# A change to a kernel

A Trainium2 kernel in raw Bass. Each change is traced through the code before it is run; then its result is given, and at the end why.

## The inputs

From the reference program:

~~~python
kernel_name = 'mk_seq_postln_d1_jaxref_r8_516b1a'
~~~

The reference program's inputs, by name, type and shape:

~~~text
L0_attn_X: float32 [8, 512, 128]
L0_attn_W_in: float32 [644, 128]
L0_attn_conv_w: float32 [384, 4]
L0_attn_conv_b: float32 [384]
L0_attn_dt_bias: float32 [4]
L0_attn_A_log: float32 [4]
L0_attn_D: float32 [4]
L0_attn_norm_w: float32 [256]
L0_attn_W_out: float32 [128, 256]
L0_ffn_w_qkv: float32 [128, 384]
L0_ffn_w_o: float32 [128, 128]
L0_ffn_g1: float32 [128]
L0_ffn_b1: float32 [128]
L0_ffn_wg: float32 [128, 8]
L0_ffn_w1: float32 [8, 128, 512]
L0_ffn_bb1: float32 [8, 512]
L0_ffn_w2: float32 [8, 512, 128]
L0_ffn_bb2: float32 [8, 128]
L0_ffn_g2: float32 [128]
L0_ffn_b2: float32 [128]
~~~

## The kernel

This version passes the check below. Parts that the changes do not touch are left out, as marked.

~~~python
import numpy as np
import concourse.bass as bass
from concourse import mybir
from contextlib import ExitStack
F32 = mybir.dt.float32
BF16 = mybir.dt.bfloat16
U32 = mybir.dt.uint32
ALU = mybir.AluOpType
ACT = mybir.ActivationFunctionType
AX = mybir.AxisListType
P = 128
BATCH, SEQ, D = 8, 512, 128
TILES = SEQ // P
EPS = 1e-5
DI, NS, MH, HD, TAPS = 256, 64, 4, 64, 4
# ... lines 16 to 19 left out
AH, DH = 16, 8
PARTS = 3
# ... lines 22 to 25 left out
SCALE = (DH ** -0.5, 1.0)
class Row:
    def __init__(self, it, p):
        self.it, self.p = it, p
    def __call__(self, per, k):
        return self.it * (2 * per) + (self.p * per + k)
# ... lines 32 to 47 left out
        self.row, self.n = row, 0
# ... lines 49 to 74 left out
        self.first = -(-nc.sbuf_base // 32) * 32
# ... lines 76 to 107 left out
def mamba_layer(nc, X, W_in, conv_w, conv_b, dt_bias, A_log, Dskip, norm_w, W_out, b2, w_qkv, x1_dram, x1b_dram, qk_parts, v_dram, qk):
    sems = []
    with ExitStack() as ctx:
# ... lines 111 to 128 left out
        ident = sb("ident", [P, P])
        ones = sb("ones", [P, P])
        upto = sb("upto", [P, P])
        after = sb("after", [P, P])
# ... lines 133 to 136 left out
        xT = sb("xT", [P, SEQ])
# ... lines 138 to 169 left out
        x1 = [sb(f"x1o{p}", [P, TILES, D]) for p in range(2)]
# ... lines 171 to 173 left out
        wqk = sb("wqk", [P, 2, DH, AH])
        x1T = sb("x1T", [P, SEQ])
        part = [[sb(f"part{n}{p}", [P, PARTS, SEQ], BF16) for p in range(2)] for n in range(2)]
        rest = [sb(f"rest{n}", [P, SEQ]) for n in range(2)]
        v = [sb(f"v_a{p}", [P, TILES, D]) for p in range(2)]
        ps = ctx.enter_context(nc.psum_tensor("psA", [P, 8, 512], F32))
        def bank(k, n=1):
            return ps[:, k:k + n, :].rearrange("p k n -> p (k n)")
        w_in_sem, proj_loaded = sem("weights_loaded"), sem("projections_loaded")
        consts = sem("constants_made")
        setup_ps = sem("setup_transposed")
        setup_sb = sem("setup_copied")
        x_in = [sem(f"x_loaded{k}") for k in range(XBUF)]
        x1_used = [sem(f"x1_stored{p}") for p in range(2)]
        b2_loaded, x1b_ready, x1b_used = sem("b2_loaded"), sem("x1b_ready"), [sem(f"x1b_stored{p}") for p in range(2)]
        xT_ps, xT_sb, conv_ps, dt_ps, z_ps = sem("xT_ps"), sem("xT_sb"), sem("conv_ps"), sem("dt_ps"), sem("z_ps")
        tap0, conv_done, silu = sem("tap0"), sem("conv_done"), sem("silu")
        c_moved, u_ready, ln_ready, a_ready = [sem(f"c_moved{p}") for p in range(2)], sem("u_ready"), sem("ln_ready"), sem("a_ready")
        xtr_ps, bctr_ps, btok_ready = sem("xtr_ps"), sem("bctr_ps"), sem("btok_ready")
        xdt_ready, dx_ready = sem("xdt_ready"), sem("dx_ready")
        cs_ps, ecs_ready = sem("cs_ps"), sem("ecs_ready")
        ra_ready, seg_ps, decay_ready, m_ready, xw_ready = sem("ra_ready"), sem("seg_ps"), sem("decay_ready"), sem("m_ready"), sem("xw_ready")
        g_ps, hn_ps, h_ready = sem("g_ps"), sem("hn_ps"), sem("h_ready")
        intra_ps, intra_read, inter_ps = sem("intra_ps"), sem("intra_read"), sem("inter_ps")
        y_ready, ss_ready, rstd_ready = sem("y_ready"), sem("ss_ready"), sem("rstd_ready")
        yT_ps, yT_sb, o_ps = sem("yT_ps"), sem("yT_sb"), sem("o_ps")
        r_ready, var_ready, rstd2_ready, x1_ready = sem("r_ready"), sem("var_ready"), sem("rstd2_ready"), sem("x1_ready")
        front_own, scan_own, tail_own, act_own, pool_own = sem("front_own"), sem("scan_own"), sem("tail_own"), sem("act_own"), sem("pool_own")
        wqkv_loaded, w_ordered = sem("wqkv_loaded"), sem("wqk_ordered")
        x1T_ps, x1T_sb, qk_ps, v_ps, v_sb = sem("x1T_ps"), sem("x1T_sb"), sem("qk_ps"), sem("v_ps"), sem("v_sb")
        first_part, rest_ready, second_part, third_part = sem("first_part"), sem("rest_ready"), sem("second_part"), sem("third_part")
        stored = [sem(f"qkv_stored{p}") for p in range(2)]
        sp_passed, pool_passed, dve_passed = sem("sp_passed_a"), sem("pool_passed_a"), sem("dve_passed_a")
        block = ctx.enter_context(nc.Block())
        x_rows = X.rearrange("b (t p) d -> b p t d", p=P)
        x1_rows = x1_dram.rearrange("b (t p) d -> b p t d", p=P)
        x1b_rows = x1b_dram.rearrange("b (t p) d -> b p t d", p=P)
# ... lines 211 to 216 stand in the diff
                pe.wait_ge(decay_ready, row(4, c - 1))
            nc.tensor.matmul(bank(4 + c % 2), after[:, :], ra[c % 2][:, :, :].rearrange("p h n -> p (h n)"),
                             start=True, stop=False)
            nc.tensor.matmul(bank(4 + c % 2).rearrange("p (h n) -> p h n", n=P), hide[:, :],
                             ident16[:, :].unsqueeze(1).broadcast_to([P, MH, P]), start=False, stop=True).then_inc(seg_ps, 1)
        def intra(pe, row, c):
# ... lines 223 to 234 stand in the diff
            ins.then_inc(intra_ps, 1)
        def first_scores(pe, *units):
            for u in units:
                if u % (NMAX // GROUPS) == 0:
# ... lines 239 to 244 stand in the diff
                qk.scores(u, 0, bank(FIRST_BANK[u]))
        def first_maxima(dve, *units):
            for u in units:
                dve.wait_ge(qk.s_ps, u + 1)
                qk.largest(u, bank(FIRST_BANK[u]))
        def turn_x1(pe, b):
            pe.wait_ge(x1_ready, b + 1)
# ... lines 252 to 276 stand in the diff
        def _(sp):
            sp.dma_start(win[:, :, :], W_in[0:PROJ - MH, :].rearrange("(c p) d -> p c d", p=P)).then_inc(proj_loaded, 16)
            sp.dma_start(win_dt[:, :], W_in[PROJ - MH:PROJ, :]).then_inc(proj_loaded, 16)
            sp.dma_start(wout[:, :], W_out).then_inc(proj_loaded, 16)
            sp.dma_start(xin[0][:, :, :], x_rows[0]).then_inc(x_in[0], 16)
            sp.dma_start(nw[:, :], norm_w.rearrange("(k p) -> p k", p=P), allow_slow_non_contiguous=True).then_inc(w_in_sem, 16)
            sp.dma_start(cw[:, :, :], conv_w.rearrange("(c p) k -> p c k", p=P)).then_inc(w_in_sem, 16)
            sp.dma_start(cb[:, :], conv_b.rearrange("(c p) -> p c", p=P), allow_slow_non_contiguous=True).then_inc(w_in_sem, 16)
            sp.dma_start(dtb[:, :], over_partitions(dt_bias)).then_inc(w_in_sem, 16)
            sp.dma_start(a_log[:, :], over_partitions(A_log)).then_inc(w_in_sem, 16)
            sp.dma_start(dskip[:, :], over_partitions(Dskip)).then_inc(w_in_sem, 16)
            sp.dma_start(xin[1][:, :, :], x_rows[1]).then_inc(x_in[1], 16)
            sp.dma_start(b2b[:, :], over_partitions(b2)).then_inc(b2_loaded, 16)
            sp.dma_start(wqkv[:, :], w_qkv).then_inc(wqkv_loaded, 16)
            sp.wait_ge(consts, 12)
            for q in range(2):
                sp.dma_start(qk.k[q][QK_ROWS:MAX_ROWS, :, :], kones[:, :].unsqueeze(1).broadcast_to([PARTS, AH, SEQ])).then_inc(qk.kones_loaded, 16)
            def store_qkv(b):
                for n in range(2):
                    sp.wait_ge(third_part, 2 * b + n + 1)
                    sp.dma_start(qk_parts[n][b].rearrange("s c n -> c s n"), part[n][b % 2][:, :, :]).then_inc(stored[b % 2], 16)
                sp.wait_ge(v_sb, b + 1)
                sp.dma_start(v_rows[b], v[b % 2][:, :, :]).then_inc(stored[b % 2], 16)
            def load_qk(b):
                sp.wait_ge(stored[b % 2], 48)
                for g in range(GROUPS):
                    for s in range(PARTS):
                        qk.load_q(sp, qk_parts[0], b, g, s)
                        qk.load_k(sp, qk_parts[1], b, g, s)
            def store_x1b(b):
                sp.wait_ge(x1b_ready, b + 1)
                sp.dma_start(x1b_rows[b], x1b[b % 2][:, :, :]).then_inc(x1b_used[b % 2], 16)
            def move_c(it, p):
                row, q = Row(it, p), p % 2
                wait_apart(sp, silu, row(3, 2), sp_passed)
# ... lines 312 to 316 left out
            def body(it, p, first, load, last):
# ... lines 318 to 323 left out
                if not first:
                    sp.wait_ge(x1_ready, before(1, 1))
                    sp.dma_start(x1_rows[it * 2 + p - 1], x1[(p - 1) % 2][:, :, :]).then_inc(x1_used[(p - 1) % 2], 16)
# ... lines 327 to 342 left out
            sp.dma_start(x1_rows[BATCH - 1], x1[1][:, :, :]).then_inc(x1_used[1], 16)
# ... lines 344 to 352 left out
        def _(pool):
            nc.gpsimd.memset(ones[:, :], 1.0).then_inc(consts, 1)
            pool.wait_ge(consts, 1)
            nc.gpsimd.affine_select(out=ident[:, :], in_=ones[:, :], compare_op=ALU.is_equal, fill=0.0, base=0,
# ... lines 357 to 382 left out
            def xw_step(row, c):
# ... lines 384 to 386 left out
                pool.wait_ge(decay_ready, row(4, c + 1))
# ... lines 388 to 406 left out
            def shift(b):
# ... lines 408 to 412 left out
                nc.gpsimd.tensor_tensor(x1b[b % 2][:, :, :], x1[b % 2][:, :, :], b2b[:, :].unsqueeze(1).broadcast_to([P, TILES, D]),
                                        ALU.add).then_inc(x1b_ready, 1)
            def split(b, n):
                pool.wait_ge(rest_ready, 2 * b + n + 1)
                nc.gpsimd.tensor_copy(part[n][b % 2][:, 1, :], rest[n][:, :]).then_inc(second_part, 1)
                pool.wait_ge(second_part, 2 * b + n + 1)
                nc.gpsimd.tensor_tensor(part[n][b % 2][:, 2, :], rest[n][:, :], part[n][b % 2][:, 1, :],
                                        ALU.subtract).then_inc(third_part, 1)
            def body(it, p, first, last):
                row, before, next_row = Row(it, p), Row(it, p - 1), Row(it, p + 1)
# ... lines 423 to 436 left out
                if not last:
                    ra_step(next_row, 0)
# ... lines 439 to 447 left out
        def _(act):
            act.wait_ge(w_in_sem, 16 * 6)
            nc.scalar.activation(a_neg[:, :], a_log[:, :], ACT.Exp).then_inc(setup_sb, 1)
            def xT_copy(b):
                act.wait_ge(xT_ps, b + 1)
                if b:
                    act.wait_ge(z_ps, b)
                nc.scalar.activation(xT[:, :], bank(x_bank(b)), ACT.Copy).then_inc(xT_sb, 1)
            def newest_tap(row, c):
                act.wait_ge(conv_ps, row(3, c + 1))
                act.wait_ge(silu, row(3, 0))
                nc.scalar.activation(acc[:, c, :], bank(6 + c % 2), ACT.Identity, bias=cb[:, c:c + 1],
                                     scale=cw[:, c, TAPS - 1:TAPS]).then_inc(tap0, 1)
            def softplus_exp(row):
                act.wait_ge(u_ready, row(3, 2))
                nc.scalar.activation(eu[:, :, :], absu[:, :, :], ACT.Exp, scale=-1.0).then_inc(ln_ready, 1)
            def softplus_ln(row):
                act.wait_ge(u_ready, row(3, 3))
                nc.scalar.activation(lnu[:, :, :], one_e[:, :, :], ACT.Ln).then_inc(ln_ready, 1)
            def silus(it, p):
                row, before, q = Row(it, p), Row(it, p - 1), p % 2
                old = not (isinstance(it, int) and it * 2 + p < 2)
                act.wait_ge(conv_done, row(3, 2))
                if old:
                    act.wait_ge(intra_ps, before(4, 0))
                nc.scalar.activation(xc[q][:, :, :], acc[:, 0:2, :], ACT.Silu).then_inc(silu, 1)
                act.wait_ge(conv_done, row(3, 3))
                if old:
                    act.wait_ge(c_moved[q], (it + p // 2) * 16)
                    act.wait_ge(bctr_ps, before(1, 0))
                    act.wait_ge(g_ps, before(1, 0))
                nc.scalar.activation(bc[q][:, :], acc[:, 2, :], ACT.Silu).then_inc(silu, 1)
                act.wait_ge(z_ps, row(1, 1))
                if old:
                    act.wait_ge(y_ready, before(1, 0))
# ... lines 483 to 488 stand in the diff
            def decays(row, c):
                act.wait_ge(seg_ps, row(4, c + 1))
                used = row(4, c - 1)
                if not (isinstance(used, int) and used <= 0):
                    act.wait_ge(m_ready, used)
                    act.wait_ge(xw_ready, row(3, max(c - 1, 0)))
                nc.scalar.activation(decay[c % 2][:, :, :].rearrange("p h n -> p (h n)"), bank(4 + c % 2),
                                     ACT.Exp).then_inc(decay_ready, 1)
            def b_copy(row):
                act.wait_ge(bctr_ps, row(1, 1))
                act.wait_ge(hn_ps, row(3, 0))
                nc.scalar.activation(btok[:, :, :], bank(2).rearrange("p (t n) -> p t n", t=TILES)[:, :, 0:NS],
                                     ACT.Copy).then_inc(btok_ready, 1)
            def squares(row, half):
                act.wait_ge(y_ready, row(1, 1))
                act.wait_ge(rstd_ready, row(1, 0))
                for t in range(2 * half, 2 * half + 2):
                    if t >= 1:
                        act.wait_ge(ss_ready, row(4, t))
                    nc.scalar.activation(sq[:, :], y[:, t, :], ACT.Square, accum_out=ss[:, t:t + 1]).then_inc(ss_ready, 1)
            def yT_copy(row):
                act.wait_ge(yT_ps, row(1, 1))
                act.wait_ge(o_ps, row(1, 0))
                nc.scalar.activation(yT[:, :, :].rearrange("p k n -> p (k n)"), bank(4, 2), ACT.Copy).then_inc(yT_sb, 1)
            def x1T_copy(b):
# ... lines 514 to 529 stand in the diff
                newest_tap(start, c)
            softplus_exp(start)
            newest_tap(start, 2)
            softplus_ln(start)
            silus(0, 0)
# ... lines 535 to 562 stand in the diff
                    silus(it, p + 1)
                if it * 2 + p + 2 < BATCH:
                    xT_copy(it * 2 + p + 2)
            all_rows(act, body)
            squares(Row(BATCH // 2 - 1, 1), 0)
# ... lines 568 to 574 stand in the diff
        def _(dve):
            dve.wait_ge(setup_ps, 1)
            nc.vector.tensor_copy(winT[:, :], bank(0, 2)[:, 0:PROJ]).then_inc(setup_sb, 1)
            dve.wait_ge(w_in_sem, 16 * 6)
            for k in range(2):
                nc.vector.tensor_scalar(woutT[:, k, :], bank(2)[:, k * P:(k + 1) * P], nw[:, k:k + 1], 0.5,
                                        ALU.mult, ALU.mult).then_inc(setup_sb, 1)
            dve.wait_ge(consts, 8)
            dve.wait_ge(setup_sb, 4)
# ... lines 584 to 595 stand in the diff
            def taps(row, c):
                dve.wait_ge(tap0, row(3, c + 1))
                for k in range(TAPS - 1):
                    s = TAPS - 1 - k
                    if k:
                        front.wait()
                    ins = nc.vector.scalar_tensor_tensor(out=acc[:, c, s:SEQ], in0=bank(6 + c % 2)[:, 0:SEQ - s],
                                                         scalar=cw[:, c, k:k + 1], in1=acc[:, c, s:SEQ],
                                                         op0=ALU.mult, op1=ALU.add)
                    if k < TAPS - 2:
                        front.add(ins)
                    else:
                        ins.then_inc(conv_done, 1)
            def steps_e(row):
                dve.wait_ge(ln_ready, row(2, 1))
                nc.vector.tensor_scalar(one_e[:, :, :], eu[:, :, :], 1.0, None, ALU.add).then_inc(u_ready, 1)
            def steps_dt(row):
                dve.wait_ge(u_ready, row(3, 3))
                front.add(nc.vector.tensor_scalar(den[:, :, :], one_e[:, :, :], -1.0, 1e-30, ALU.add, ALU.max))
                front.wait()
                front.add(nc.vector.reciprocal(den[:, :, :], den[:, :, :]))
                front.wait()
                dve.wait_ge(ln_ready, row(2, 2))
                front.add(nc.vector.tensor_tensor(lnu[:, :, :], lnu[:, :, :], den[:, :, :], ALU.mult))
                front.wait()
                front.add(nc.vector.tensor_scalar(den[:, :, :], one_e[:, :, :], 1.0, None, ALU.is_equal))
                front.wait()
                front.add(nc.vector.tensor_tensor(lnu[:, :, :], lnu[:, :, :], den[:, :, :], ALU.add))
                front.wait()
                front.add(nc.vector.tensor_tensor(lnu[:, :, :], lnu[:, :, :], eu[:, :, :], ALU.mult))
                front.wait()
# ... lines 627 to 636 left out
            def x_by_token(row):
# ... lines 638 to 646 left out
                nc.vector.tensor_tensor(dx[:, :, :].rearrange("p t (h d) -> p t h d", h=MH), bank(0, 2).rearrange("p (t h d) -> p t h d", t=TILES, h=MH),
                                        dskip[:, :].unsqueeze(1).unsqueeze(3).broadcast_to([P, TILES, MH, HD]),
                                        ALU.mult).then_inc(dx_ready, 1)
            def masked(row, c):
                dve.wait_ge(g_ps, row(1, 1))
                dve.wait_ge(decay_ready, row(4, c + 1))
# ... lines 653 to 656 left out
            def states(row):
# ... lines 658 to 662 left out
                nc.vector.tensor_copy(hs[0:NS, 1, :], bank(2)[0:NS, 0:DI]).then_inc(h_ready, 1)
                for c in range(1, TILES - 1):
                    dve.wait_ge(h_ready, row(3, c))
# ... lines 666 to 670 left out
                    nc.vector.tensor_tensor(hs[0:NS, c + 1, :], hs[0:NS, c + 1, :], src, ALU.add).then_inc(h_ready, 1)
            def y_steps(row, p):
# ... lines 673 to 675 left out
                nc.vector.tensor_tensor(y[:, :, :].rearrange("p t n -> p (t n)"), bank(0, 2),
                                        dx[:, :, :].rearrange("p t n -> p (t n)"), ALU.add).then_inc(intra_read, 1)
# ... lines 678 to 683 left out
                dve.wait_ge(intra_read, row(1, 1))
                scan.add(nc.vector.tensor_tensor(y[:, 1:TILES, :], y[:, 1:TILES, :], t1[:, 1:TILES, :], ALU.add))
                scan.wait()
                dve.wait_ge(silu, row(3, 3))
# ... lines 688 to 697 left out
                                                         scalar=rstd[:, t:t + 1], in1=xin[b % XBUF][:, t, :],
                                                         op0=ALU.mult, op1=ALU.add)
                    if t == TILES - 1:
                        ins.then_inc(r_ready, 1)
                    else:
                        tail.add(ins)
                tail.wait()
                dve.wait_ge(r_ready, row(1, 1))
                for t in range(TILES):
                    ins = nc.vector.bn_stats(bst[:, t, :], r[:, t, :])
                tail.add(ins)
                dve.wait_ge(rstd2_ready, row(1, 0))
                tail.wait_apart(dve_passed)
                for t in range(TILES):
                    ins = nc.vector.bn_aggr(mv[:, t, :], bst[:, t, :])
                ins.then_inc(var_ready, 1)
                tail.end()
            def normalise(row, it, p):
                dve.wait_ge(var_ready, row(1, 1))
                dve.wait_ge(rstd2_ready, row(1, 1))
                dve.wait_ge(x1_used[p % 2], (it + p // 2) * 16)
                if it * 2 + p >= 2:
                    dve.wait_ge(x1b_ready, it * 2 + p - 1)
                    dve.wait_ge(x1T_ps, it * 2 + p - 1)
                for t in range(TILES):
                    ins = nc.vector.scalar_tensor_tensor(out=x1[p % 2][:, t, :], in0=r[:, t, :], scalar=mv[:, t, 0:1],
                                                         in1=rstd2[:, t:t + 1].broadcast_to([P, D]),
                                                         op0=ALU.subtract, op1=ALU.mult)
                ins.then_inc(x1_ready, 1)
            def rests(b):
                for n in range(2):
# ... lines 729 to 741 stand in the diff
            taps(start, 2)
            steps_dt(start)
# ... lines 744 to 754 stand in the diff
                if not last:
                    steps_e(next_row)
                if not last:
# ... lines 758 to 765 stand in the diff
                if not last:
                    taps(next_row, 1)
                masked(row, 3)
                if last:
                    first_maxima(dve, 4)
                states(row)
                if not last:
                    taps(next_row, 2)
                y_steps(row, p)
                if not last:
                    steps_dt(next_row)
            all_rows(dve, body)
            end = Row(BATCH // 2 - 1, 1)
            first_maxima(dve, *range(5, 11))
            residual(end, BATCH - 1)
            rests(BATCH - 2)
            first_maxima(dve, 11, 12, 13)
            normalise(end, BATCH // 2 - 1, 1)
            first_maxima(dve, *range(14, 20))
            rests(BATCH - 1)
            first_maxima(dve, *range(20, FIRST_UNITS))
        @block.tensor
        def _(pe):
            pe.wait_ge(proj_loaded, 16 * 3)
            pe.wait_ge(consts, 2)
            for c in range(PROJ // P):
                nc.tensor.transpose(bank(0, 2)[:, c * P:(c + 1) * P], win[:, c, :], ident[:, :])
            nc.tensor.transpose(bank(1)[:, P:P + MH], win_dt[:, :], ident[0:MH, 0:MH])
            for k in range(2):
                ins = nc.tensor.transpose(bank(2)[:, k * P:(k + 1) * P], wout[:, k * P:(k + 1) * P], ident[:, :])
            ins.then_inc(setup_ps, 1)
            def turn_x(b):
                pe.wait_ge(x_in[b % XBUF], 16 * (b // XBUF + 1))
                if b == 1:
                    pe.wait_ge(setup_sb, 5)
                if b >= 2:
                    pe.wait_ge(h_ready, 3 * (b - 1))
                for t in range(TILES):
# ... lines 804 to 820 stand in the diff
                pe.wait_ge(conv_done, row(3, 3))
                for t in range(TILES):
                    ins = nc.tensor.matmul(bank(6, 2)[:, t * DI:(t + 1) * DI], xT[:, t * P:(t + 1) * P],
                                           winT[:, 0:DI], start=True, stop=True)
                ins.then_inc(z_ps, 1)
            def turn_xc(row, p):
                pe.wait_ge(silu, row(3, 1))
                pe.wait_ge(intra_read, row(1, 0))
                for t in range(TILES):
                    for k in range(2):
                        ins = nc.tensor.transpose(bank(0, 2)[:, t * DI + k * P:t * DI + (k + 1) * P],
                                                  xc[p % 2][:, k, t * P:(t + 1) * P], ident[:, :])
                ins.then_inc(xtr_ps, 1)
# ... lines 834 to 845 stand in the diff
                for t in range(TILES):
                    ins = nc.tensor.matmul(bank(3)[:, t * P:(t + 1) * P], bc[q][:, t * P:(t + 1) * P],
                                           cz[q][:, t * P:(t + 1) * P], start=True, stop=True)
                ins.then_inc(g_ps, 1)
            def turn_bc(row, p):
                pe.wait_ge(r_ready, row(1, 0))
                for t in range(TILES):
                    ins = nc.tensor.transpose(bank(2)[:, t * P:(t + 1) * P], bc[p % 2][:, t * P:(t + 1) * P], ident[:, :])
                ins.then_inc(bctr_ps, 1)
            def state(row, c):
                pe.wait_ge(btok_ready, row(1, 1))
                pe.wait_ge(xw_ready, row(3, c + 1))
                if c == 2:
                    pe.wait_ge(m_ready, row(4, 4))
                out = bank(2)[0:NS, c * DI:(c + 1) * DI] if c < 2 else bank(3)[0:NS, 0:DI]
# ... lines 861 to 866 stand in the diff
                                     start=True, stop=True).then_inc(inter_ps, 1)
            def turn_y(row):
                pe.wait_ge(y_ready, row(1, 1))
                for t in range(TILES):
                    for k in range(2):
                        ins = nc.tensor.transpose(bank(4 + k)[:, t * P:(t + 1) * P], y[:, t, k * P:(k + 1) * P], ident[:, :])
                ins.then_inc(yT_ps, 1)
            def out_projection(row):
                pe.wait_ge(yT_sb, row(1, 1))
                for t in range(TILES):
                    for k in range(2):
                        ins = nc.tensor.matmul(bank(2)[:, t * P:(t + 1) * P], yT[:, k, t * P:(t + 1) * P],
                                               woutT[:, k, :], start=(k == 0), stop=(k == 1))
                ins.then_inc(o_ps, 1)
            turn_x(0)
            pe.wait_ge(setup_sb, 5)
            pe.wait_ge(consts, 11)
            start = Row(0, 0)
            project_dt(start)
            for c in range(CH):
                conv(start, c)
            turn_x(1)
            project_z(start)
# ... lines 890 to 897 stand in the diff
                if not first:
                    out_projection(before)
# ... lines 900 to 916 stand in the diff
                state(row, 1)
# ... lines 918 to 925 stand in the diff
                if not last:
                    conv(next_row, 2)
                intra(pe, row, 1)
                if last:
                    first_scores(pe, 4)
                state(row, 2)
                intra(pe, row, 2)
                intra(pe, row, 3)
                from_states(row, p)
                if it * 2 + p + 2 < BATCH:
                    turn_x(it * 2 + p + 2)
                if not last:
                    project_z(next_row)
                    turn_xc(next_row, p + 1)
# ... lines 940 to 955 stand in the diff
    end_stage(nc, sems)
E, TOPK, F = 8, 2, 512
FC = F // P
TOKENS = BATCH * SEQ
ALL_TILES = TOKENS // P
PAY = D + 2
RESULTS = TOPK * TOKENS
NOWHERE = 1 << 20
SPLIT = 6
PART_ROWS = (SPLIT, BATCH - SPLIT)
REGION = [rows * SEQ + P for rows in PART_ROWS]
BASE = [0, E * REGION[0] + P]
SLOTS = BASE[1] + E * REGION[1] + P
PART_TILES = [TOPK * TILES * rows + E - 1 for rows in PART_ROWS]
FIRST_TILE = [0, PART_TILES[0]]
JOBS = sum(PART_TILES)
CHAIN = 21
LOGITS_READ, COUNTED, DIFFERENCE, MOVED = 1, 13, 14, 16
PLAN = 25
CONSTS = 17
RING = 12
BIAS = D + FC
EXP_UNITS = [(g, kt, h, n) for g in range(GROUPS) for kt, n in ((0, 1), (1, 1), (2, 2), (3, 4)) for h in range(0, 4, n)]
NEXP, STEPS = len(EXP_UNITS), GROUPS * TILES
EXP_COUNT = NEXP + 1
LAST_UNIT = {g * TILES + kt: u for u, (g, kt, _, _) in enumerate(EXP_UNITS)}
PBUF = 4
MAX_DONE_AT = 36
PV_LAG = 5
PLACES = [("copy last pv", 0, 5), ("last heads", GROUPS - 1, 6), ("last divide", GROUPS - 1, 7), ("out", 0, 8), ("copy out", 0, 9),
# ... lines 986 to 1008 left out
def schedule(b):
    out, done = [], 0
    last_unit = LAST_UNIT
    for slot in range(NEXP):
        out.append(("exp", slot))
        upto = min(NMAX, (slot + 1) * NMAX // MAX_DONE_AT)
        out += [("max", u) for u in range(done, upto)]
        done = upto
# ... lines 1017 to 1026 left out
    assert done == NMAX
# ... lines 1028 to 1049 left out
def attention_and_experts(nc, x1_dram, x1b_dram, q_parts, k_parts, v_dram, qk, w_o, g1, b1, wg, w1, bb1, w2, bb2, g2, slots, results, out):
    sems = []
    with ExitStack() as ctx:
# ... lines 1053 to 1063 left out
        ident = sb("ident_c", [P, P])
# ... lines 1065 to 1153 left out
        gain_done, h_ready = sem("gain_done"), sem("att_h_ready")
# ... lines 1155 to 1165 left out
        y_ps, y_ready, gated = sem("y_ps"), sem("ey_ready"), sem("gated")
# ... lines 1167 to 1182 left out
        def part(b):
# ... lines 1184 to 1200 left out
        def copy_h(sp, it, p):
            q = p % 2
            sp.wait_ge(h_ready, Row(it, p)(1, 1))
# ... lines 1204 to 1215 left out
        def _(sp):
# ... lines 1217 to 1223 left out
            def body(it, p, first, loads, last):
                row = Row(it, p)
                if not first:
                    sp.wait_ge(h_ready, Row(it, p - 1)(1, 0))
# ... lines 1228 to 1257 left out
            def load_tile(j):
                for g in range(2):
                    if j == FIRST_TILE[g]:
                        sp.wait_ge(planned[g], PLAN)
                        for b in range(BATCH):
                            if part(b) == g:
# ... lines 1264 to 1290 left out
            sp.wait_ge(h_ready, BATCH - 2)
# ... lines 1292 to 1325 left out
        def _(pool):
# ... lines 1327 to 1329 left out
            nc.gpsimd.affine_select(out=ident[:, :], in_=ones[:, :], compare_op=ALU.is_equal, fill=0.0, base=0,
# ... lines 1331 to 1370 left out
            def gain(it, p):
# ... lines 1372 to 1378 left out
                nc.gpsimd.tensor_tensor(pay[1][p % 2][:, :, 0:D], r[:, :, :], b1b[:, :].unsqueeze(1).broadcast_to([P, TILES, D]),
                                        ALU.add).then_inc(h_ready, 1)
# ... lines 1381 to 1450 left out
        def _(act):
# ... lines 1452 to 1460 left out
            def oT_copy(row, g):
                act.wait_ge(pv_ps, row(STEPS, TILES * g + TILES))
                act.wait_ge(oTt_ps, row(GROUPS, g))
                nc.scalar.activation(oT[:, :], ps[:, PV_BANK, :], ACT.Copy).then_inc(oT_sb, 1)
            def oT2_copy(row):
                act.wait_ge(oT2_ps, row(1, 1))
                act.wait_ge(o_ps, row(1, 0))
                nc.scalar.activation(oT2[:, :], ps[:, MISC, :], ACT.Copy).then_inc(oT2_sb, 1)
            def hT_copy(it, p):
# ... lines 1470 to 1472 left out
                nc.scalar.activation(hT[:, :], ps[:, MISC, :], ACT.Copy).then_inc(hT_sb, 1)
                act.wait_ge(h_ready, row(1, 1))
                for k in range(TOPK):
                    nc.scalar.activation(pay[k][q][:, :, D:D + 1].bitcast(U32).rearrange("p t a -> p (t a)"), rows_of[:, k, row_tiles(it, p)],
                                         ACT.Copy).then_inc(ids_ready, 1)
# ... lines 1478 to 1480 left out
            def turned(j):
                act.wait_ge(ehT_ps, j + 1)
                wait(act, up_ps, j - 1)
                nc.scalar.activation(hTe[j % 2][:, :], ps[:, ht_bank(j), 0:P], ACT.Copy).then_inc(ehT_sb, 1)
# ... lines 1485 to 1488 left out
            def gate_result(j):
                act.wait_ge(y_ready, j + 1)
                nc.scalar.activation(y[j % RING][:, :], y[j % RING][:, :], ACT.Copy, scale=hin[j % RING][:, D + 1:D + 2]).then_inc(gated, 1)
            def first_norm(b, half):
# ... lines 1493 to 1495 left out
                for t in range(2 * half, 2 * half + 2):
                    ins = nc.scalar.activation(n1[q][:, t, :], s1[q][:, t, :], ACT.Identity, bias=shift[0][q][:, t:t + 1],
                                               scale=lrs[0][q][:, t:t + 1])
                if half:
                    ins.then_inc(n1_ready, 1)
            def second_norm(b, half):
# ... lines 1502 to 1504 left out
                for t in range(2 * half, 2 * half + 2):
                    ins = nc.scalar.activation(o[q][:, t, :], rl[q][:, t, :], ACT.Identity, bias=shift[1][q][:, t:t + 1],
                                               scale=lrs[1][q][:, t:t + 1])
# ... lines 1508 to 1538 left out
        def _(dve):
# ... lines 1540 to 1588 left out
            def choose(it, p, i):
# ... lines 1590 to 1618 left out
                elif i == 14:
                    dve.wait_ge(pos_ps, row(1, 1))
                    ins = v.tensor_tensor(pos[:, :, :], ps[:, MISC, 0:TILES * E].rearrange("p (t e) -> p t e", e=E),
                                          by_tile(count[part(it * 2 + p)][:, :].unsqueeze(1)), ALU.add)
                elif i == 15:
                    ends = count[part(it * 2 + p)]
# ... lines 1625 to 1804 left out
        def _(pe):
# ... lines 1806 to 1813 left out
            def max_rows(row):
                wait_apart(pe, mx_ready, row(NMAX, NMAX), pe_passed)
                nc.tensor.transpose(ps[0:TILES * AH, MISC, 0:P], mx[:, :, :].rearrange("p h t -> p (h t)"),
                                    ident[:, :]).then_inc(mxT_ps, 1)
# ... lines 1818 to 1849 left out
            def heads(row, g):
                pe.wait_ge(oT_sb, row(GROUPS, g + 1))
                pe.wait_ge(otok_ready, row(2 * GROUPS, 2 * g))
                for t in range(TILES):
                    ins = nc.tensor.transpose(ps[:, MISC, t * P:(t + 1) * P], oT[:, t * P:(t + 1) * P], ident[:, :])
                ins.then_inc(oTt_ps, 1)
            def out_proj(row):
                pe.wait_ge(otok_ready, row(2 * GROUPS, 2 * GROUPS))
                for t in range(TILES):
                    ins = nc.tensor.transpose(ps[:, MISC, t * P:(t + 1) * P], otok[:, t, :], ident[:, :])
# ... lines 1860 to 1866 left out
            def turn_h(it, p):
                pe.wait_ge(h_ready, Row(it, p)(1, 1))
                for t in range(TILES):
                    ins = nc.tensor.transpose(ps[:, MISC, t * P:(t + 1) * P], pay[1][p % 2][:, t, 0:D], ident[:, :])
# ... lines 1871 to 1894 left out
            def turn(j):
# ... lines 1896 to 1899 left out
                nc.tensor.transpose(ps[:, ht_bank(j), 0:P], hin[j % RING][:, 0:D], ident[:, :]).then_inc(ehT_ps, 1)
# ... lines 1901 to 1977 left out
def layer(nc, X, W_in, conv_w, conv_b, dt_bias, A_log, Dskip, norm_w, W_out,
# ... lines 1979 to 1981 left out
    x1 = dram("x1_rows", (BATCH, SEQ, D))
# ... lines 1983 to 1988 left out
    with ExitStack() as ctx:
        qk = QueryKeys(nc, ctx)
        mamba_layer(nc, X, W_in, conv_w, conv_b, dt_bias, A_log, Dskip, norm_w, W_out, b2, w_qkv, x1, x1b, (q_parts, k_parts), v, qk)
        attention_and_experts(nc, x1, x1b, q_parts, k_parts, v, qk, w_o, g1, b1, wg, w1, bb1, w2, bb2, g2, slots, results, out)
# ... lines 1993 to 2009 left out
~~~

## The check

Each version is built for the chip and then run in the instruction-level simulator with its race detector on. The run must end, and the outputs must be finite and agree with the reference within bounds. A version can fail by a data race, a semaphore race, a deadlock, NaN or inf, wrong values, a read of memory that it has not written, or a refusal by the build. The simulator fills memory that was never written with NaN and refuses most reads of bytes that still belong to an earlier tile.

## Change 1, to the kernel above

~~~diff
--- before.py
+++ after.py
@@ -211,6 +211,12 @@
         v_rows = v_dram.rearrange("b (t p) d -> b p t d", p=P)
         def x_bank(b):
             return 2 if b else 6
+        def x1_bank(b):
+            return 4 if b < BATCH - 1 else 0
+        def qk_bank(b, n):
+            return 6 + n if b < BATCH - 2 else 1 - n
+        def v_bank(b):
+            return 3 if b < BATCH - 2 else 1
         def seg(pe, row, c):
             pe.wait_ge(ra_ready, row(4, c + 1))
             if c >= 2:
@@ -223,12 +229,6 @@
             pe.wait_ge(m_ready, row(4, c + 1))
             if c == 0:
                 pe.wait_ge(dx_ready, row(1, 1))
-            done = row(1, 1) - 2
-            if done > 0:
-                if c == 0:
-                    pe.wait_ge(rest_ready, 2 * done)
-                if c == 2:
-                    pe.wait_ge(v_sb, done)
             for h in range(MH):
                 ins = nc.tensor.matmul(bank(0, 2)[:, c * DI + h * HD:c * DI + (h + 1) * HD], mm[c][:, h, :],
                                        xdt[:, c, h * HD:(h + 1) * HD], start=True, stop=True)
@@ -239,6 +239,7 @@
                     pe.wait_ge(qk.loaded[0][u // (NMAX // GROUPS)], QK_LOADS)
                 if u == 0:
                     pe.wait_ge(silu, 3 * BATCH)
+                    pe.wait_ge(rest_ready, 2 * (BATCH - 2))
                 used = [k for k in range(u) if FIRST_BANK[k] == FIRST_BANK[u]]
                 if used:
                     pe.wait_ge(qk.mx_ready, used[-1] + 1)
@@ -252,25 +253,30 @@
             if b == BATCH - 1:
                 pe.wait_ge(rest_ready, 2 * b)
             else:
-                pe.wait_ge(dx_ready, min(b + 3, BATCH))
-            if b == BATCH - 2:
-                pe.wait_ge(intra_read, BATCH)
+                pe.wait_ge(decay_ready, 4 * (b + 1) + 3)
             for t in range(TILES):
-                ins = nc.tensor.transpose(bank(0)[:, t * P:(t + 1) * P], x1[b % 2][:, t, :], ident[:, :])
+                ins = nc.tensor.transpose(bank(x1_bank(b))[:, t * P:(t + 1) * P], x1[b % 2][:, t, :], ident[:, :])
             ins.then_inc(x1T_ps, 1)
-        def project_qk(pe, b):
+        def project_qk(pe, b, n):
             pe.wait_ge(x1T_sb, b + 1)
             if b == 0:
                 pe.wait_ge(w_ordered, 2)
-            if b == BATCH - 1:
+            if b < BATCH - 2:
+                pe.wait_ge(silu, 3 * (b + 3))
+            elif b == BATCH - 2:
+                pe.wait_ge(intra_read, BATCH)
+            else:
                 pe.wait_ge(v_sb, b)
-            for n in range(2):
-                nc.tensor.matmul(bank(1 - n), wqk[:, n, :, :].rearrange("p d h -> p (d h)"), x1T[:, :],
-                                 start=True, stop=True).then_inc(qk_ps, 1)
+            nc.tensor.matmul(bank(qk_bank(b, n)), wqk[:, n, :, :].rearrange("p d h -> p (d h)"), x1T[:, :],
+                             start=True, stop=True).then_inc(qk_ps, 1)
         def project_v(pe, b):
-            pe.wait_ge(rest_ready, 2 * b + 1)
+            pe.wait_ge(x1T_sb, b + 1)
+            if b < BATCH - 2:
+                pe.wait_ge(h_ready, 3 * (b + 2))
+            else:
+                pe.wait_ge(rest_ready, 2 * b + 1)
             for t in range(TILES):
-                ins = nc.tensor.matmul(bank(1)[:, t * P:(t + 1) * P], x1T[:, t * P:(t + 1) * P],
+                ins = nc.tensor.matmul(bank(v_bank(b))[:, t * P:(t + 1) * P], x1T[:, t * P:(t + 1) * P],
                                        wqkv[:, 2 * D:3 * D], start=True, stop=True)
             ins.then_inc(v_ps, 1)
         @block.sync
@@ -483,6 +489,7 @@
                 nc.scalar.activation(zs[q][:, :, :].rearrange("p t n -> p (t n)"), bank(6, 2), ACT.Silu).then_inc(silu, 1)
             def cumulative(row):
                 act.wait_ge(cs_ps, row(1, 1))
+                act.wait_ge(dt_ps, min(row(1, 2), BATCH))
                 act.wait_ge(y_ready, row(1, 0))
                 nc.scalar.activation(ecs[:, :, :].rearrange("p t h -> p (t h)"), bank(3)[:, 16:32], ACT.Exp).then_inc(act_own, 1)
                 nc.scalar.activation(etot[:, :, :].rearrange("p t h -> p (t h)"), bank(3)[0:NS, 32:48], ACT.Exp).then_inc(ecs_ready, 1)
@@ -514,16 +521,17 @@
                 act.wait_ge(x1T_ps, b + 1)
                 if b:
                     act.wait_ge(v_ps, b)
-                nc.scalar.activation(x1T[:, :], bank(0), ACT.Copy).then_inc(x1T_sb, 1)
+                    act.wait_ge(qk_ps, 2 * b)
+                nc.scalar.activation(x1T[:, :], bank(x1_bank(b)), ACT.Copy).then_inc(x1T_sb, 1)
             def first_parts(b):
                 if b >= 2:
                     act.wait_ge(stored[b % 2], 48 * (b // 2))
                 for n in range(2):
                     act.wait_ge(qk_ps, 2 * b + n + 1)
-                    nc.scalar.activation(part[n][b % 2][:, 0, :], bank(1 - n), ACT.Copy, scale=SCALE[n]).then_inc(first_part, 1)
+                    nc.scalar.activation(part[n][b % 2][:, 0, :], bank(qk_bank(b, n)), ACT.Copy, scale=SCALE[n]).then_inc(first_part, 1)
             def v_copy(b):
                 act.wait_ge(v_ps, b + 1)
-                nc.scalar.activation(v[b % 2][:, :, :].rearrange("p t n -> p (t n)"), bank(1), ACT.Copy).then_inc(v_sb, 1)
+                nc.scalar.activation(v[b % 2][:, :, :].rearrange("p t n -> p (t n)"), bank(v_bank(b)), ACT.Copy).then_inc(v_sb, 1)
             start = Row(0, 0)
             xT_copy(0)
             for c in range(2):
@@ -535,28 +543,29 @@
             xT_copy(1)
             def body(it, p, first, last):
                 row, before, next_row = Row(it, p), Row(it, p - 1), Row(it, p + 1)
+                old = it * 2 + p - 2
+                if old >= 0:
+                    v_copy(old)
                 if not first:
                     squares(before, 0)
                     yT_copy(before)
+                if old >= 0:
+                    first_parts(old)
+                if not first:
                     squares(before, 1)
                 cumulative(row)
                 decays(row, 0)
                 decays(row, 1)
-                old = it * 2 + p - 2
-                if old >= 0:
-                    x1T_copy(old)
                 b_copy(row)
                 if not last:
                     softplus_exp(next_row)
                     newest_tap(next_row, 0)
-                if old >= 0:
-                    first_parts(old)
                 decays(row, 2)
                 if not last:
                     newest_tap(next_row, 1)
-                if old >= 0:
-                    v_copy(old)
                 decays(row, 3)
+                if not first:
+                    x1T_copy(it * 2 + p - 1)
                 if not last:
                     newest_tap(next_row, 2)
                     softplus_ln(next_row)
@@ -568,7 +577,8 @@
             yT_copy(Row(BATCH // 2 - 1, 1))
             squares(Row(BATCH // 2 - 1, 1), 1)
             for b in (BATCH - 2, BATCH - 1):
-                x1T_copy(b)
+                if b == BATCH - 1:
+                    x1T_copy(b)
                 first_parts(b)
                 v_copy(b)
         @block.vector
@@ -584,12 +594,13 @@
             nc.vector.tensor_scalar(a_neg[:, :], a_neg[:, :], -1.0, None, ALU.mult).then_inc(setup_sb, 1)
             dve.wait_ge(setup_sb, 5)
             front, scan, tail = Chain(dve, front_own, 13), Chain(dve, scan_own, 4), Chain(dve, tail_own, 4)
-            def steps_u(row):
+            def step_u(row):
                 front.begin(row)
                 dve.wait_ge(dt_ps, row(1, 1))
                 dve.wait_ge(a_ready, row(1, 0))
-                nc.vector.tensor_tensor(u[:, :, :], bank(7)[:, 0:16].rearrange("p (t h) -> p t h", t=TILES),
+                nc.vector.tensor_tensor(u[:, :, :], bank(3)[:, 48:64].rearrange("p (t h) -> p t h", t=TILES),
                                         dtb[:, :].unsqueeze(1).broadcast_to([P, TILES, MH]), ALU.add).then_inc(u_ready, 1)
+            def step_abs(row):
                 dve.wait_ge(u_ready, row(3, 1))
                 nc.vector.scalar_tensor_tensor(out=absu[:, :, :], in0=u[:, :, :], scalar=-1.0, in1=u[:, :, :],
                                                op0=ALU.mult, op1=ALU.max).then_inc(u_ready, 1)
@@ -729,13 +740,14 @@
                     dve.wait_ge(first_part, 2 * b + n + 1)
                     if b:
                         dve.wait_ge(third_part, 2 * (b - 1) + n + 1)
-                    nc.vector.scalar_tensor_tensor(out=rest[n][:, :], in0=bank(1 - n), scalar=SCALE[n], in1=part[n][b % 2][:, 0, :],
+                    nc.vector.scalar_tensor_tensor(out=rest[n][:, :], in0=bank(qk_bank(b, n)), scalar=SCALE[n], in1=part[n][b % 2][:, 0, :],
                                                    op0=ALU.mult, op1=ALU.subtract).then_inc(rest_ready, 1)
             dve.wait_ge(wqkv_loaded, 16)
             for n in range(2):
                 nc.vector.tensor_copy(wqk[:, n, :, :], wqkv[:, n * D:(n + 1) * D].rearrange("p (h d) -> p d h", d=DH)).then_inc(w_ordered, 1)
             start = Row(0, 0)
-            steps_u(start)
+            step_u(start)
+            step_abs(start)
             taps(start, 0)
             steps_e(start)
             taps(start, 1)
@@ -744,11 +756,15 @@
             def body(it, p, first, last):
                 row, before, next_row = Row(it, p), Row(it, p - 1), Row(it, p + 1)
                 x_by_token(row)
+                if not last:
+                    step_u(next_row)
+                if it * 2 + p >= 2:
+                    rests(it * 2 + p - 2)
                 if not first:
                     residual(before, it * 2 + p - 1)
                 masked(row, 0)
                 if not last:
-                    steps_u(next_row)
+                    step_abs(next_row)
                 masked(row, 1)
                 if last:
                     first_maxima(dve, 0, 1, 2)
@@ -758,8 +774,6 @@
                     taps(next_row, 0)
                 if not first:
                     normalise(before, it, p - 1)
-                if it * 2 + p >= 2:
-                    rests(it * 2 + p - 2)
                 masked(row, 2)
                 if last:
                     first_maxima(dve, 3)
@@ -804,17 +818,18 @@
                     ins = nc.tensor.transpose(bank(x_bank(b))[:, t * P:(t + 1) * P], xin[b % XBUF][:, t, :], ident[:, :])
                 ins.then_inc(xT_ps, 1)
             def conv(row, c):
-                if c == 1:
-                    pe.wait_ge(u_ready, row(3, 1))
-                if c == 2:
+                if c < 2:
+                    pe.wait_ge(silu, row(3, 0))
+                    if row(1, 0) >= 3:
+                        pe.wait_ge(rest_ready, 2 * (row(1, 0) - 3) + c + 1)
+                else:
                     pe.wait_ge(conv_done, row(3, 1))
                 nc.tensor.matmul(bank(6 + c % 2), winT[:, DI + c * P:DI + (c + 1) * P], xT[:, :],
                                  start=True, stop=True).then_inc(conv_ps, 1)
             def project_dt(row):
                 pe.wait_ge(xT_sb, row(1, 1))
-                pe.wait_ge(silu, row(3, 0))
-                for t in range(TILES):
-                    ins = nc.tensor.matmul(bank(7)[:, t * MH:(t + 1) * MH], xT[:, t * P:(t + 1) * P],
+                for t in range(TILES):
+                    ins = nc.tensor.matmul(bank(3)[:, 48 + t * MH:48 + (t + 1) * MH], xT[:, t * P:(t + 1) * P],
                                            winT[:, PROJ - MH:PROJ], start=True, stop=True)
                 ins.then_inc(dt_ps, 1)
             def project_z(row):
@@ -834,12 +849,16 @@
             def sums(row):
                 pe.wait_ge(a_ready, row(1, 1))
                 pe.wait_ge(h_ready, row(3, 0))
+                if row(1, 0) >= 2:
+                    pe.wait_ge(v_sb, row(1, 0) - 1)
                 nc.tensor.matmul(bank(3)[:, 16:32], upto[:, :], a[:, :, :].rearrange("p t h -> p (t h)"),
                                  start=True, stop=True)
                 nc.tensor.matmul(bank(3)[0:NS, 32:48], ones[:, 0:NS], a[:, :, :].rearrange("p t h -> p (t h)"),
                                  start=True, stop=True).then_inc(cs_ps, 1)
             def c_by_b(row, it, p):
                 q = p % 2
+                if it * 2 + p < BATCH - 1:
+                    pe.wait_ge(u_ready, Row(it, p + 1)(3, 1))
                 pe.wait_ge(silu, row(3, 2))
                 pe.wait_ge(c_moved[q], (it + p // 2 + 1) * 16)
                 pe.wait_ge(ecs_ready, row(1, 1))
@@ -861,6 +880,8 @@
                 nc.tensor.matmul(out, btok[:, c, :], xw[:, c, :], start=True, stop=True).then_inc(hn_ps, 1)
             def from_states(row, p):
                 pe.wait_ge(decay_ready, row(4, 4))
+                if row(1, 0) > 0:
+                    pe.wait_ge(x1T_sb, row(1, 0))
                 for c in range(1, TILES):
                     pe.wait_ge(h_ready, row(3, c))
                     nc.tensor.matmul(bank(4, 2)[:, c * DI:(c + 1) * DI], cz[p % 2][:, c * P:(c + 1) * P], hs[:, c, :],
@@ -890,8 +911,14 @@
             turn_xc(start, 0)
             def body(it, p, first, last):
                 row, before, next_row = Row(it, p), Row(it, p - 1), Row(it, p + 1)
+                old = it * 2 + p - 2
+                if old >= 0:
+                    project_v(pe, old)
+                    project_qk(pe, old, 0)
                 if not first:
                     turn_y(before)
+                if old >= 0:
+                    project_qk(pe, old, 1)
                 sums(row)
                 if not last:
                     project_dt(next_row)
@@ -900,17 +927,12 @@
                 seg(pe, row, 0)
                 c_by_b(row, it, p)
                 seg(pe, row, 1)
-                old = it * 2 + p - 2
-                if old >= 0:
-                    turn_x1(pe, old)
                 turn_bc(row, p)
                 if last:
                     first_scores(pe, 0, 1)
-                state(row, 0)
                 if not last:
                     conv(next_row, 0)
-                if old >= 0:
-                    project_qk(pe, old)
+                state(row, 0)
                 seg(pe, row, 2)
                 if not last:
                     conv(next_row, 1)
@@ -918,8 +940,8 @@
                 seg(pe, row, 3)
                 if last:
                     first_scores(pe, 2)
-                if old >= 0:
-                    project_v(pe, old)
+                if not first:
+                    turn_x1(pe, it * 2 + p - 1)
                 if last:
                     first_scores(pe, 3)
                 intra(pe, row, 0)
@@ -940,16 +962,17 @@
             all_rows(pe, body)
             first_scores(pe, 5, 6, 7)
             turn_y(Row(BATCH // 2 - 1, 1))
-            turn_x1(pe, BATCH - 2)
             first_scores(pe, 8, 9, 10)
             out_projection(Row(BATCH // 2 - 1, 1))
-            project_qk(pe, BATCH - 2)
+            project_qk(pe, BATCH - 2, 0)
+            project_qk(pe, BATCH - 2, 1)
             first_scores(pe, 11)
             project_v(pe, BATCH - 2)
             first_scores(pe, 12, 13, 14, 15, 16)
             turn_x1(pe, BATCH - 1)
             first_scores(pe, 17, 18)
-            project_qk(pe, BATCH - 1)
+            project_qk(pe, BATCH - 1, 0)
+            project_qk(pe, BATCH - 1, 1)
             first_scores(pe, 19, 20)
             project_v(pe, BATCH - 1)
             first_scores(pe, *range(21, FIRST_UNITS))
~~~

### Trace

1. Hunks in order.
- Bank helpers: x1_bank (4, last batch 0), qk_bank (6+n; batches 6 and 7 use 1-n), v_bank (3; batches 6 and 7 use 1).
- `intra` loses the rest_ready and v_sb waits; `first_scores` gains rest_ready >= 12.
- turn_x1 waits on decay_ready; project_qk is split by n, with new waits; project_v waits on x1T_sb and h_ready.
- `cumulative` gains a dt_ps wait. x1T_copy gains a qk_ps wait.
- ACT body: v_copy(old) first, then squares, yT_copy, first_parts(old); x1T_copy(i-1) after decays(3). The ACT tail skips x1T_copy(6).
- DVE: steps_u is split and reads bank 3 columns 48:64; rests moves early in the body.
- PE: conv, project_dt, sums, c_by_b and from_states change waits or banks; the body is reordered and so is the tail.

2. Bank 3 within row i. `sums` writes 16:48 after h_ready 3i (state 2 of row i-1 read) and v_sb >= i-1, which is v_copy(i-2). For i=2 that is v_sb >= 1 and for i=7 it is 6. `project_dt(next_row)` then writes 48:64. Does it meet ACT's read of 16:48? `act.wait_ge(dt_ps, min(row(1, 2), BATCH))` gives i+2, after that write; at i=7 it gives 8, the full total. c_by_b overwrites the bank after ecs_ready and `u_ready, Row(it, p + 1)(3, 1)`, so both readers are finished. PE writes are covered here.

3. Can those two readers overlap? `cumulative(i)` on ACT and `step_u(i+1)` on DVE both start from dt_ps >= i+2 and read bank 3, all partitions. No printed wait orders one behind the other (x_by_token's own waits are partly left out). The Trainium skill's PSUM page counts two engines reading one bank and quadrant at once as a collision. Whether the checker models read against read is not known, so this stays a possible conflict.

4. Bank 3 for v. project_v(i-2), at the head of row i, waits h_ready >= 3*(b+2) = 3i, so the states of row i-1 are read. b=0 at i=2 needs 6 and b=5 at i=7 needs 21; both are reached in the preceding row.

5. Banks 6 and 7. project_qk(b, n) waits silu >= 3(b+3) = 3(i+1), so z of row i is read. Does the next conv overwrite q/k before the rests? conv(next, c) waits rest_ready >= 2(i-2)+c+1; at i=2 that is 1 and 2, exactly rests(0). c=2 reuses bank 6 after conv_done of c=0. For i=7, first_scores waits rest_ready 12, which is rests(5). Closed by those waits.

6. Bank 4. turn_x1(i-1) in row i waits decay_ready >= 4i+3, so decays 0 and 2 have read bank 4. from_states waits x1T_sb >= i, which is x1T_copy(i-1). Batch 0: 7, then 1. This holds. x1 itself: x1_ready >= i comes from normalise(i-1) on DVE in row i, before masked(2).

7. Is there a cycle? In row i, PE's project_v and project_qk 0 need only row i-1 results. v_copy, squares 0 and yT_copy follow, the last needing turn_y, which PE issues next. project_qk 1 then feeds first_parts. DVE's rests need first_part, while residual needs o_ps, behind yT_sb. c_by_b needs step_u(i+1), which stands before rests on DVE. conv 0 needs rests(i-2), not state 0. decays(3) needs seg 3, before turn_x1, and x1T_copy follows it. No cycle is seen.

8. x1T reuse. x1T_copy(i-1) waits v_ps >= i-1 and qk_ps >= 2(i-1), so all matmuls of batch i-2 have read x1T. At i=7, 6 and 12.

9. Tail. Batch 6's copy is now in the loop, and `if b == BATCH - 1` avoids a second one. project_qk(6) writes banks 1 and 0 after intra_read 8; v(6) writes bank 1 after rest_ready 13. turn_x1(7) writes bank 0 after rest_ready 14, and project_qk(7) writes bank 1 after v_sb 7. The counts match. The FIRST_BANK values are left out.

10. SBUF buffers behind the moved ACT copies. `v[b % 2]` has two slots, stored by SP: `sp.dma_start(v_rows[b], v[b % 2]...).then_inc(stored[b % 2], 16)`. The guard against overwriting a slot is `act.wait_ge(stored[b % 2], 48 * (b // 2))`, and it stands in first_parts, not in v_copy. Before the change first_parts(old) came ahead of v_copy(old), so it covered v too. Now v_copy(old) is the first instruction of the body and first_parts(old) comes after it.

11. Is there another order? Take b=4, row 6: v_copy(4) writes v[0], which the DMA of v(2) reads. ACT has last waited stored[0] in first_parts(2), at >= 48, meaning the stores of batch 0. The stores of batch 2 need stored[0] >= 96, first awaited in first_parts(4), after the write. v_copy(4) itself waits only `v_ps, b + 1`. That leads back through project_v to x1T_sb 5 and h_ready 18. first_parts(3) waits on stored[1], the other slot. `sums` waits v_sb, which means copied, not stored.

12. Could SP's queue supply the order? SP issues later DMAs (move_c, x rows) whose semaphores other engines await. The DMA page says completion is not FIFO per issuing engine. load_qk waits stored only at 48, enough at most for the first use of each slot; its calls are left out. It cannot cover b=4 or b=5. b=6 is safe, since the tail still runs first_parts(6) before v_copy(6).

13. part[n][b % 2] is still written after the guard in first_parts. The rest buffers keep their third_part wait.

14. Ranking. The deadlock, bank-write and counting checks close. The v slots lose their only guard for b = 4 and 5 (and possibly 2 and 3). The ACT write to v[0] against the DMA's read is unordered on every schedule, even if the DMA usually ends long before. The bank 3 read pair in step 3 is a second, less certain conflict of the same class. The values would probably be right, so the race detector is the likely place of failure: a data race on v_a0 or v_a1 is forecast.

Verdict before the run: it fails with a data race (chance of passing: 12 in 100).

### Result

The version failed with a data race.

~~~text
PsumBankConflict: PSUM bank conflict (core 0): Activation READ(psA) and the earlier DVE READ(psA) both use PSUM bank 3, partitions 0-31, and nothing orders them: the earlier instruction is DVE instruction #29 and engine Activation is only synchronized with DVE instructions through #26.
Prior Instruction I-1239 : DVE TensorTensor wait:S[a_ready]>=1 out=[dt.float32@u_set:[[16, 128], [1, 16]]] in=[dt.float32@psA_set+1584:[[4096, 128], [1, 16]], dt.float32@dtb_set:[[4, 128], [0, 4], [1, 4]]] op=AluOpType.add  update:S[u_ready]++1
Current Instruction I-609 : ACT Activation wait:S[y_ready]>=0 out=[dt.float32@ecs_set:[[16, 128], [1, 16]]] in=[dt.float32@psA_set+1552:[[4096, 128], [1, 16]], 0, 1, 0] func=ActivationFunctionType.Exp  update:S[act_own]++1
~~~

## Trying a fix

Step 3 found this: I-609 is the first Exp of `cumulative`, I-1239 is `step_u`, both reading bank 3, with Activation synchronized only through DVE #26, not #29. The repair must order these reads. Steps 10 to 12 only suspect the missing store guard on v, mended too.

~~~diff
--- before.py
+++ after.py
@@ -531,4 +531,6 @@
                     nc.scalar.activation(part[n][b % 2][:, 0, :], bank(qk_bank(b, n)), ACT.Copy, scale=SCALE[n]).then_inc(first_part, 1)
             def v_copy(b):
+                if b >= 2:
+                    act.wait_ge(stored[b % 2], 48 * (b // 2))
                 act.wait_ge(v_ps, b + 1)
                 nc.scalar.activation(v[b % 2][:, :, :].rearrange("p t n -> p (t n)"), bank(v_bank(b)), ACT.Copy).then_inc(v_sb, 1)
@@ -598,4 +600,5 @@
                 front.begin(row)
                 dve.wait_ge(dt_ps, row(1, 1))
+                dve.wait_ge(ecs_ready, row(1, 0))
                 dve.wait_ge(a_ready, row(1, 0))
                 nc.vector.tensor_tensor(u[:, :, :], bank(3)[:, 48:64].rearrange("p (t h) -> p t h", t=TILES),
~~~

`step_u` for row i+1 now waits for ecs_ready i+1, the end of `cumulative(i)`, which needs no later DVE work. `v_copy(b)` waits for 48*(b//2), so the store of batch b-2 has ended. The new waits could close a cycle only through left-out lines, chiefly SP's place for `store_qkv`. A bank conflict hidden by the first, or the left-out FIRST_BANK values, is the larger risk; a pass is more likely than not. Chance of passing: 70 in 100.

The patched version passed the check.

The passing run bears out step 3: of the two added waits, only the `ecs_ready` wait orders the reported reads, and it cures that fault. The patched version was not run on a chip. It gives up the overlap of `cumulative(i)` with `step_u(i+1)` and the DVE work queued behind it. No run tested the `v_copy` guard alone: "the missing store guard on v" rests on left-out SP lines, and the guard may add more order than needed, holding `squares` and `yT_copy` behind a store.

## Why change 1 failed

The rule that decides the case is in the Trainium skill's PSUM page: two engines may not use one bank and 32-partition quadrant at once, reads included. Before the change, dt stood in bank 7, so these two reads were in different banks and needed no order. A chip could be harmed where the reads overlap: that page gives a `PSUM_COLLISION` error and wrong data for ACT and DVE reads, even at disjoint columns (not run here).

The trace in hindsight. The predicted fault was the wrong one: step 14 rested on `v`, while the reported pair is step 3's. Step 3 named both instructions and the missing wait, and the message settles its doubt: read against read is modelled.

False in step 14: "a data race on v_a0 or v_a1 is forecast" (the pair is in psA, bank 3), and "less certain" (it is the reported one). Its "lose their only guard" and "is unordered on every schedule" claim more than the trace could show, since steps 10 to 12 leaned on partly omitted SP code. The report names no `v` pair, and the patched version carries both waits, so its pass does not decide whether `v` needed one.

To carry over. When a PSUM result moves to another bank, list every engine that reads or writes any columns of the new bank in the same 32-partition quadrants, and check that waits, direct or through a chain, order each pair of accesses by different engines, reads against reads included; a shared wait on the producing matmul releases both readers and does not order one behind the other.
